# A change to a kernel

A Trainium2 kernel in Tile. Each change is traced through the code before it is run; then its result is given, and at the end why.

## The inputs

From the reference program:

~~~python
kernel_name = 'mk_prb_d2_jaxref_r4_c920f0'
~~~

The reference program's inputs, by name, type and shape:

~~~text
L0_attn_x: float32 [8, 512, 256]
L0_attn_W_in: float32 [1024, 256]
L0_attn_conv_w: float32 [512, 1, 4]
L0_attn_conv_b: float32 [512]
L0_attn_W_xproj: float32 [48, 512]
L0_attn_W_dt: float32 [512, 16]
L0_attn_b_dt: float32 [512]
L0_attn_A_log: float32 [512, 16]
L0_attn_D_param: float32 [512]
L0_attn_W_out: float32 [256, 512]
L0_ffn_w_gate: float32 [704, 256]
L0_ffn_w_up: float32 [704, 256]
L0_ffn_w_down: float32 [256, 704]
L1_attn_w_qkv: float32 [768, 256]
L1_attn_b_qkv: float32 [768]
L1_attn_w_out: float32 [256, 256]
L1_attn_b_out: float32 [256]
L1_ffn_wqkv: float32 [2, 256, 1536]
L1_ffn_q_scale: float32 [2, 64]
L1_ffn_k_scale: float32 [2, 64]
L1_ffn_wo: float32 [2, 512, 256]
L1_ffn_ln_g: float32 [2, 256]
L1_ffn_ln_b: float32 [2, 256]
L1_ffn_w1: float32 [2, 256, 1364]
L1_ffn_b1: float32 [2, 1364]
L1_ffn_w2: float32 [2, 682, 256]
L1_ffn_b2: float32 [2, 256]
~~~

## The kernel

This version passes the check below. Parts that the changes do not touch are left out, as marked.

~~~python
from contextlib import ExitStack
from itertools import chain
import concourse.bass as bass
import concourse.tile as tile
from concourse import mybir
from concourse.masks import make_identity
from concourse._compat import with_exitstack
FP = mybir.dt.float32
BF = mybir.dt.bfloat16
AF = mybir.ActivationFunctionType
ALU = mybir.AluOpType
AX = mybir.AxisListType
PSUM = bass.MemoryType.PSUM
DRAM = bass.MemoryType.DRAM
P = 128
NB, L, D = 8, 512, 256
NT = L // P
KC = D // P
DI, NS, DR = 512, 16, 16
NC = DI // P
FI = 704
FB = 88
QB = 16
NI = (FI + P - 1) // P
NH, HD, HP = 16, 16, 32
LH, LD = 8, 64
IN = LH * LD
DEPTH = 2
HID = 682
NHC = (HID + P - 1) // P
# ... lines 31 to 36 stand in the diff
    pe, dve, act, pool, sp = nc.tensor, nc.vector, nc.scalar, nc.gpsimd, nc.sync
    flip = [0]
    def evac(dst, src):
        flip[0] ^= 1
        if flip[0]:
# ... lines 42 to 89 stand in the diff
            while at * steps < (i + 1) * others:
                at += 1
                next(other, None)
        for _ in other:
            pass
    def alone(strand):
        for _ in strand:
            pass
    const = ctx.enter_context(tc.tile_pool(name="const", bufs=1))
    dram = ctx.enter_context(tc.tile_pool(name="dram", bufs=2, space=DRAM))
    ident = const.tile([P, P], FP, name="ident")
    make_identity(nc, ident)
    eps_t = const.tile([P, 1], FP, name="eps_t")
    pool.memset(eps_t, EPS)
    def load(p, src, shape, name, eng=sp):
        t = p.tile(shape, FP, name=name)
        eng.dma_start(t, src)
        return t
    def chunks(w):
        return w.rearrange("(k p) n -> p k n", p=P)
    x1_d = [dram.tile([P, NT, D], FP, tag=f"x1_{b}", bufs=1, name=f"x1_{b}") for b in range(NB)]
    with ExitStack() as s0:
        w0 = s0.enter_context(tc.tile_pool(name="w0", bufs=1))
        w1 = s0.enter_context(tc.tile_pool(name="io0", bufs=2))
        sm = s0.enter_context(tc.tile_pool(name="sm0", bufs=3))
# ... lines 115 to 128 stand in the diff
        w_xp = load(w0, chunks(a["w_xp"]), [P, NC, P], "w_xp")
        w_dt = w0.tile([RD + DR, DI], FP, name="w_dt")
        sp.dma_start(w_dt[RD:, :], a["w_dt"])
        b_dt = load(w0, a["b_dt"], [P, NC], "b_dt")
# ... lines 133 to 360 stand in the diff
        sm = s1.enter_context(tc.tile_pool(name="sm1", bufs=4, reuse_waits="tile"))
        one = s1.enter_context(tc.tile_pool(name="one1", bufs=1, reuse_waits="tile"))
        rot = s1.enter_context(tc.tile_pool(name="rot1", bufs=2, reuse_waits="tile"))
        pmm = s1.enter_context(tc.tile_pool(name="pmm1", bufs=6, space=PSUM, reuse_waits="tile"))
        po = s1.enter_context(tc.tile_pool(name="po1", bufs=2, space=PSUM, reuse_waits="tile"))
        def load_x1(b):
            t = w1.tile([P, NT, D], FP, tag="x1", name=f"x1s_{b}")
            sp.dma_start(t, x1_d[b])
            return t
        x1_first = load_x1(0)
        wq = load(w0, chunks(a["wq"]), [P, KC, D], "wq")
        wk = load(w0, chunks(a["wk"]), [P, KC, D], "wk")
        wv = load(w0, chunks(a["wv"]), [P, KC, D], "wv")
        bq = load(w0, a["bq"], [P, 4], "bq")
        bk = load(w0, a["bk"], [P, 4], "bk")
        even = load(w0, a["even"], [P, 2], "even")
        evenq = w0.tile([P, 2], FP, name="evenq")
        dve.tensor_scalar(evenq, even, 0.25, None, ALU.mult)
        dve.tensor_scalar(bq, bq, 0.25, None, ALU.mult)
        bv = load(w0, a["bv"].unsqueeze(0).to_broadcast([P, D]), [P, D], "bv")
        wao = load(w0, chunks(a["wao"]), [P, KC, D], "wao")
        bsum = load(w0, a["bao"].unsqueeze(0).to_broadcast([P, D]), [P, D], "bsum")
        b2l = rot.tile([P, L], FP, tag="rv", bufs=1, name="b2l")[:, :D]
        sp.dma_start(b2l, a["b2"][DEPTH - 1].unsqueeze(0).to_broadcast([P, D]))
        pool.tensor_tensor(bsum, bsum, b2l, ALU.add)
        nms = [w0.tile([P, 2, P], FP, name=f"nm{i}") for i in range(NT)]
        for nm in nms:
            pool.memset(nm, 0.0)
        identb = w0.tile([P, P], BF, name="identb")
        dve.tensor_copy(identb, ident)
        ones = w0.tile([P, P], FP, name="ones")
        pool.memset(ones, 1.0 / D)
        bv_t = w0.tile([P, NT, NH, HP], FP, name="bv_t")
        pool.memset(bv_t, 0.0)
        pool.memset(bv_t[:, :, :, HD : HD + 1], 1.0)
        raw = rot.tile([P, L], FP, tag="rv", bufs=1, name="raw_mask")[:, : 2 * P]
        raw = raw.rearrange("p (m n) -> p m n", n=P)
        sp.dma_start(raw, a["mask"].rearrange("m p n -> p m n"))
        msk = [w0.tile([P, 4, P], BF, name=f"mask{w}") for w in range(2)]
        for j in range(4):
            dve.tensor_copy(msk[0][:, j, :], raw[:, 1, :])
            dve.tensor_copy(msk[1][:, j, :], raw[:, j % 2, :])
        shapes = {
            "wqkv": [P, KC, 3 * IN], "tab": [P, 4, NT, LD], "wo": [P, IN // P, D],
            "wf1": [P, KC, 2 * HID], "wf2": [P, NHC, D],
        }
        lng, lnb, b1, b2c = [], [], [], []
        for l in range(DEPTH):
            lng.append(load(w0, a["lng"][l], [P, KC], f"lng{l}"))
            lnb.append(load(w0, a["lnb"][l], [P, KC], f"lnb{l}"))
            b1.append(load(w0, a["b1"][l], [P, 2, NHC], f"b1{l}"))
            b2c.append(load(w0, a["b2c"][l], [P, KC], f"b2c{l}"))
        held = {}
        def fetch(b, l, *tags):
            for tag in tags if b < NB else ():
                src = tab_d[l] if tag == "tab" else chunks(a[tag][l])
                held[tag] = one.tile(shapes[tag], FP, tag=tag, name=tag)
                sp.dma_start(held[tag], src)
        S0 = 8
        def stream(name, tag="s"):
            s = w1.tile([P, KC, L + S0], FP, tag=tag, name=name)
            pool.memset(s[:, 1, S0 - 1 : S0], 0.0)
            return s
        def shifted(s, k, t0=0, n=L):
            at = S0 + t0 - (k == 1)
            return s[:, k, at : at + n]
        def inv_sqrt(dst, src, bias=0.0):
            act.activation(dst, src, AF.Ln, bias=bias)
            act.activation(dst, dst, AF.Exp, scale=-0.5)
        def rows(g):
            return slice(g * HP, (g + 1) * HP)
        def both(x, j):
            return x.rearrange("p (j n) -> p j n", n=P)[:, 0 : j + 1 : j, :]
# ... lines 434 to 436 left out
        def proj(b):
            x1 = x1s[b] = load_x1(b) if b else x1_first
            xn = one.tile([P, NT, D], FP, tag="hn", name="xn")
            st = sm.tile([P, NT, 6], FP, tag="ln_st", bufs=2, name="ln_st")
            mv = sm.tile([P, NT, 2], FP, tag="ln_mv", bufs=2, name="ln_mv")
            rs = sm.tile([P, NT], FP, tag="ln_rs", bufs=2, name="ln_rs")
            for t in range(NT):
                dve.bn_stats(st[:, t, :], x1[:, t, :])
                dve.bn_aggr(mv[:, t, :], st[:, t, :])
            inv_sqrt(rs, mv[:, :, 1], eps_t)
            for t in range(NT):
                dve.tensor_scalar(
                    xn[:, t, :], x1[:, t, :], mv[:, t, 0:1], rs[:, t : t + 1], ALU.subtract, ALU.mult
                )
            yield
            s = ss_[b] = stream("s0", "s0")
            to_channels(xn, s[:, :, S0:], pmm, "mm")
            yield
            qt = one.tile([P, 4, L], FP, tag="bqt", name="qt")
            kt = one.tile([P, 4, L], FP, tag="bkt", name="kt")
            bs[b] = qt, kt
            for dst, wt, bias, sc in ((qt, wq, bq, evenq), (kt, wk, bk, even)):
                for j in range(KC):
                    ps = pmm.tile([P, L], FP, tag="mm", name="ps_qk")
# ... lines 461 to 465 left out
                    for e in range(2):
                        c = 2 * j + e
                        dve.tensor_scalar(
                            dst[:, c, :], ps, sc[:, e : e + 1], bias[:, c : c + 1], ALU.mult, ALU.add
                        )
                    yield
            for t in range(0, NT, 2):
                ps = pmm.tile([P, L], FP, tag="mm", name="ps_v")
# ... lines 474 to 479 left out
                for i in range(2):
                    dve.tensor_tensor(
                        bv_t[:, t + i, :, :HD], ps[:, i * D : (i + 1) * D].rearrange("p (h d) -> p h d", d=HD),
                        bv.rearrange("p (h d) -> p h d", d=HD), ALU.add,
                    )
                yield
        def smax(b, p):
            qt, kt = bs[b][:2]
            cs = (2 * p, 2 * p + 1)
            back = []
            def to_rows(w):
                pt = pmm.tile([P, L], FP, tag="mm", name="pt_nm")
                for i in range(2):
                    pe.transpose(pt[:, i * P : (i + 1) * P], nms[w][:, i, :], ident)
                qw = qt[:, cs[0] : cs[0] + 2, w * P : (w + 1) * P]
                dve.tensor_tensor(qw, qw, pt[:, : 2 * P].rearrange("p (c n) -> p c n", n=P), ALU.add)
            for w, part in ((1, cs), (2, cs), (3, cs), (0, cs[:1]), (0, cs[1:])):
                banks = [pmm.tile([P, L], FP, tag="mm", name="ps_s") for g in range(4)]
                for i, c in enumerate(part):
                    for g in range(4):
# ... lines 500 to 503 left out
                        else:
                            pe.matmul(halves(banks[g], i), q_, both(k_, w), start=True, stop=True)
                for g in range(4):
                    at = [i * P + g * HP + (1 - i) * HD for i in range(2)]
                    nm = nms[w].rearrange("p i n -> p (i n)")
                    if w == 0:
                        i = part[0] % 2
                        dve.tensor_reduce(nm[:, at[i] : at[i] + 1], banks[g], AX.X, ALU.max, negate=True)
                    else:
                        dve.tensor_reduce(
                            nm[:, at[0] : at[1] + 1 : at[1] - at[0]], banks[g].rearrange("p (i n) -> p i n", i=2),
                            AX.X, ALU.max, negate=True,
                        )
                if back:
                    to_rows(back.pop())
                if part != cs[:1]:
                    back.append(w)
                yield
            to_rows(0)
            yield
        def st(b, p):
            qt, kt = bs[b][:2]
            if p == 0:
                bs[b] += (one.tile([P, 4, L], FP, tag="bot", name="ot"),)
            ot = bs[b][2]
            late = []
            def values(c, js, pts, o):
                for i, j in enumerate(js):
                    for g in range(4):
                        h = 4 * c + g
                        v_ = bv_t[:, j, h, :]
                        dst = o[rows(g), :]
                        if j == 0:
                            pe.matmul(dst, v_, pts[g], start=True, stop=False)
                        else:
                            pe.matmul(both(dst, j), v_, halves(pts[g], i), start=False, stop=(j == NT - 1))
                if js[-1] == NT - 1:
                    evac(ot[:, c, :], o)
            for c in (2 * p, 2 * p + 1):
                for js in ((0,), (1, 2), (3,)):
                    banks = [pmm.tile([P, L], FP, tag="mm", name="ps_st") for g in range(4)]
                    n = L if js == (0,) else 2 * P * len(js)
                    for i, j in enumerate(js):
                        for g in range(4):
# ... lines 548 to 551 left out
                            else:
                                pe.matmul(halves(banks[g], i), k_, both(q_, j), start=True, stop=True)
                    pts = []
                    for g in range(4):
                        pt = rot.tile([P, L], FP, tag="pr", bufs=12, name="pt_e")
                        act.activation(pt[:, :n], banks[g][:, :n], AF.Exp)
# ... lines 558 to 566 left out
        def outer(b):
            ot, x1 = bs.pop(b)[2], x1s[b]
            for t in range(NT):
                ps = pmm.tile([P, L], FP, tag="mm", name="pt_o")
# ... lines 571 to 573 left out
                rs = sm.tile([P, NH], FP, tag="rs", name="rs")
                dve.reciprocal(rs, ph[:, :, HD])
                on = rot.tile([P, D], FP, tag="on", bufs=1, name="on")
# ... lines 577 to 581 left out
                ps = pmm.tile([P, L], FP, tag="mm", name="pt_on")
# ... lines 583 to 587 left out
                ps = pmm.tile([P, L], FP, tag="mm", name="ps_ao")
# ... lines 589 to 594 left out
        def qkv(b, l):
            tc.keep_in_program_order(act.preload_act_table_set("natural_log_exp_and_others"))
            s = ss_.pop(b)
            wqkv, tab = held["wqkv"], held["tab"]
# ... lines 599 to 602 left out
            hd = LD // 2
# ... lines 604 to 606 left out
                    pt = pmm.tile([P, L], FP, tag="mm", name="pt_qk")
# ... lines 608 to 615 left out
                    ps = pmm.tile([P, L], FP, tag="mm", name="ps_qkv")
# ... lines 617 to 628 left out
                    sq, r2 = (rot.tile([P, LH, LD], FP, tag="ht", bufs=6, name=n) for n in ("sq", "r2"))
# ... lines 630 to 646 left out
        def attn(b):
# ... lines 648 to 650 left out
            def scores(w, p):
# ... lines 652 to 655 left out
                    ps = pmm.tile([P, L], FP, tag="mm", name="ps_ls")
# ... lines 657 to 670 left out
                for r in range(2):
                    nm = sm.tile([P, 2], FP, tag="nm", name="nm")
                    rs = sm.tile([P, 2], FP, tag="lrs", bufs=6, name="lrs")
# ... lines 674 to 677 left out
                    for i in range(2):
                        at = slice(i * nk, (i + 1) * nk)
# ... lines 680 to 685 left out
            def scaled(w, p, keys, prs):
                nk = len(keys) * P
                for pr, rs in prs:
                    dve.reciprocal(rs, rs)
                    for i in range(2):
                        at = slice(i * nk, (i + 1) * nk)
                        dve.tensor_scalar(pr[:, at], pr[:, at], rs[:, i : i + 1], None, ALU.mult)
                return w, p, keys, prs
            def turn(w, p, keys, prs):
                prts = []
                for pr, rs in prs:
                    pt = pmm.tile([P, L], FP, tag="mm", name="pt")
                    n = 2 * len(keys) * P
                    for j in range(2 * len(keys)):
                        pe.transpose(pt[:, j * P : (j + 1) * P], pr[:, j * P : (j + 1) * P], ident)
                    prt = rot.tile([P, L], FP, tag="pr", bufs=12, name="prt")
                    evac(prt[:, :n], pt[:, :n])
                    prts.append(prt)
                return w, p, keys, prts
# ... lines 705 to 721 left out
            stages = [scores, scaled, turn, values]
            units = [(w, p) for w in range(NT) for p in range(2)]
            at = [None] * len(stages)
            for i in range(len(units) + len(stages) - 1):
                at = [units[i] if i < len(units) else None] + at[:-1]
# ... lines 727 to 730 left out
        def ffn(b, l):
# ... lines 732 to 735 left out
                ps = pmm.tile([P, L], FP, tag="mm", name="ps_wo")
# ... lines 737 to 745 left out
            pm = pmm.tile([P, L], FP, tag="mm", name="ps_mu")
# ... lines 747 to 751 left out
            pv = pmm.tile([P, L], FP, tag="mm", name="ps_var")
# ... lines 753 to 765 left out
            ht = []
            for c in range(NHC):
                m = min(P, HID - c * P)
                pa = pmm.tile([P, L], FP, tag="mm", name="ps_a")
                pg = pmm.tile([P, L], FP, tag="mm", name="ps_g")
# ... lines 771 to 777 left out
                ht.append(rot.tile([P, L], FP, tag="ht", bufs=6, name="ht"))
# ... lines 779 to 787 left out
                    ps = pmm.tile([P, L], FP, tag="mm", name="ps_w2")
# ... lines 789 to 801 left out
            for t in range(NT):
                cols = slice(t * P, (t + 1) * P)
                ps = pmm.tile([P, L], FP, tag="mm", name="ps_y")
# ... lines 805 to 820 left out
        for b in range(NB):
            more = b + 1 < NB
# ... lines 823 to 828 left out
def kernel(**inputs):
# ... lines 830 to 834 left out
    def cols(x):
# ... lines 836 to 848 left out
    half = np.arange(0, LD, 2, dtype=f)
# ... lines 850 to 853 left out
    scale = np.tile(base[None, :] ** ((tok - L // 2) / f(P // 2))[:, None], 2)
# ... lines 855 to 862 left out
    for at in PIECES:
# ... lines 864 to 914 left out
~~~

## The check

Each version is built for the chip and then run in the instruction-level simulator with its race detector on. The run must end, and the outputs must be finite and agree with the reference within bounds. A version can fail by a data race, a semaphore race, a deadlock, NaN or inf, wrong values, a read of memory that it has not written, or a refusal by the build. The simulator fills memory that was never written with NaN and refuses most reads of bytes that still belong to an earlier tile. Tile gives a tile its slot at its first write; tiles of one tag take their slots in the order in which the code first writes them, while other ready work may be reordered; a deadlock over slots is found when the kernel is built. The race detector takes semaphore waits and drains, with what follows from them, as order. Queue order serves between TensorE's matmuls and transposes, except in the row-tile case below; on another engine it does not order a compute instruction's write after an earlier compute instruction's read, whatever the distance. It also counts as data races, when nothing orders them, two engines on one PSUM bank and 32-partition quadrant, reads included; two matmuls from different row tiles of one tiling mode into one bank and quadrant; and two Pool instructions in which different Q7 cores both read or both write the same 16 partitions, the cores being counted from each operand's start partition. A wait on an engine's compute instruction covers its earlier compute instructions. Most reads of SBUF or PSUM bytes last written under another tensor's name are refused, padding included.

## Change 1, to the kernel above

~~~diff
--- before.py
+++ after.py
@@ -31,6 +31,13 @@
 RD, RC, PIECES = 32, 48, (0, 64, 96)
 EPS = 1e-5
 MASKED = -1e30
+class Ordered:
+    def __init__(self, tc, engine):
+        self.tc, self.engine = tc, engine
+    def __getattr__(self, name):
+        def issue(*args, **kwargs):
+            return self.tc.keep_in_program_order(getattr(self.engine, name)(*args, **kwargs))
+        return issue
 @with_exitstack
 def tile_kernel(ctx: ExitStack, tc: tile.TileContext, a: dict, out: bass.AP):
     nc = tc.nc
@@ -42,48 +49,12 @@
             dve.tensor_copy(dst, src)
         else:
             act.copy(dst, src)
-    def rsqrt(dst, var, eps):
-        act.activation(dst, var, AF.Sqrt, bias=eps)
-        dve.reciprocal(dst, dst)
-    def layernorm(x, xn, sm):
-        st = sm.tile([P, NT, 6], FP, tag="ln_st", name="ln_st")
-        mv = sm.tile([P, NT, 2], FP, tag="ln_mv", name="ln_mv")
-        rs = sm.tile([P, NT], FP, tag="ln_rs", name="ln_rs")
-        for t in range(NT):
-            dve.bn_stats(st[:, t, :], x[:, t, :])
-            dve.bn_aggr(mv[:, t, :], st[:, t, :])
-        rsqrt(rs, mv[:, :, 1], eps_t)
-        for t in range(NT):
-            dve.tensor_scalar(
-                xn[:, t, :], x[:, t, :], mv[:, t, 0:1], rs[:, t : t + 1], ALU.subtract, ALU.mult
-            )
     def to_channels(x, dst, ptr, tag="tr"):
         for k in range(KC):
             ps = ptr.tile([P, L], FP, tag=tag, name="ps_tr")
             for t in range(NT):
                 pe.transpose(ps[:, t * P : (t + 1) * P], x[:, t, k * P : (k + 1) * P], ident)
             evac(dst[:, k, :], ps)
-    def fp4(src, dst, p, f, q, sm):
-        n = f // QB
-        amax = sm.tile([P, FI // QB], FP, tag="q_amax", name="q_amax")[:p, :n]
-        sc = sm.tile([P, FI // QB], FP, tag="q_sc", name="q_sc")[:p, :n]
-        r = sm.tile([P, FI // QB], FP, tag="q_r", name="q_r")[:p, :n]
-        v = q.tile([P, FI], FP, tag="q_v", name="q_v")[:p, :f]
-        m = q.tile([P, FI], BF, tag="q_m", name="q_m")[:p, :f]
-        def blocks(x):
-            return x.rearrange("p (n b) -> p n b", b=QB)
-        def spread(x):
-            return x.unsqueeze(2).to_broadcast([p, n, QB])
-        dve.tensor_reduce(amax, blocks(src), AX.X, ALU.max, apply_absolute_value=True)
-        dve.tensor_scalar(sc, amax, 1.0 / 6.0, 1e-12, ALU.mult, ALU.max)
-        dve.reciprocal(r, sc)
-        dve.tensor_scalar(r, r, 1.0 - 2.0**-23, None, ALU.mult)
-        pool.tensor_tensor(blocks(v), blocks(src), spread(r), ALU.mult)
-        act.activation(m, v, AF.Abs, scale=2.0**22)
-        dve.tensor_scalar(m, m, (1.0 + 2.0**-7) * 2.0**22, None, ALU.max)
-        dve.tensor_tensor(v, v, m, ALU.add)
-        dve.tensor_tensor(v, v, m, ALU.subtract)
-        pool.tensor_tensor(blocks(dst), blocks(v), spread(sc), ALU.mult)
     def beside(main, other, steps, others):
         at, other = 0, iter(other)
         for i, _ in enumerate(main):
@@ -115,14 +86,16 @@
         one = s0.enter_context(tc.tile_pool(name="one0", bufs=1))
         rot = s0.enter_context(tc.tile_pool(name="rot0", bufs=3))
         q = s0.enter_context(tc.tile_pool(name="q0", bufs=2))
-        pmm = s0.enter_context(tc.tile_pool(name="pmm0", bufs=2, space=PSUM))
-        pb = s0.enter_context(tc.tile_pool(name="pb0", bufs=2, space=PSUM))
-        pda = s0.enter_context(tc.tile_pool(name="pda0", bufs=2, space=PSUM))
+        MM = 4
+        pmm = s0.enter_context(tc.tile_pool(name="pmm0", bufs=MM, space=PSUM))
+        pbu = s0.enter_context(tc.tile_pool(name="pbu0", bufs=3, space=PSUM))
         py = s0.enter_context(tc.tile_pool(name="py0", bufs=1, space=PSUM))
+        pe, dve, act, pool = (Ordered(tc, e) for e in (nc.tensor, nc.vector, nc.scalar, nc.gpsimd))
         def load_x(b):
-            t = w1.tile([P, NT, D], FP, tag="x", name=f"x_{b}")
+            t = w1.tile([P, NT, D], FP, tag="x", bufs=3, name=f"x_{b}")
             sp.dma_start(t, a["x"][b].rearrange("(t p) d -> p t d", p=P))
             return t
+        x_first = load_x(0)
         w_in = load(w0, chunks(a["w_in"]), [P, KC, 2 * DI], "w_in")
         conv_w = load(w0, a["conv_w"], [P, NC, 4], "conv_w")
         conv_b = load(w0, a["conv_b"], [P, NC], "conv_b")
@@ -133,228 +106,460 @@
         a_neg = load(w0, chunks(a["a_log"]), [P, NC, NS], "a_neg")
         d_par = load(w0, a["d_par"], [P, NC], "d_par")
         w_o = load(w0, chunks(a["w_o"]), [P, NC, D], "w_o")
-        act.activation(a_neg, a_neg, AF.Exp)
-        dve.tensor_scalar(a_neg, a_neg, -1.0, None, ALU.mult)
         sel = w0.tile([P, NS, P], BF, name="sel")
         every = w0.tile([P, NS], BF, name="every")
-        dve.tensor_copy(every, ident[:, :NS])
-        for at in PIECES[1:]:
-            dve.tensor_tensor(every, every, ident[:, at : at + NS], ALU.add)
-        for n in range(NS):
-            dve.tensor_copy(sel[:, n, :], every[:, n : n + 1].to_broadcast([P, P]))
+        def constants():
+            act.activation(a_neg, a_neg, AF.Exp)
+            dve.tensor_scalar(a_neg, a_neg, -1.0, None, ALU.mult)
+            dve.tensor_copy(every, ident[:, :NS])
+            for at in PIECES[1:]:
+                dve.tensor_tensor(every, every, ident[:, at : at + NS], ALU.add)
+            for n in range(NS):
+                dve.tensor_copy(sel[:, n, :], every[:, n : n + 1].to_broadcast([P, P]))
         w_g = w0.tile([P, KC, FI], FP, name="w_g")
         w_u = w0.tile([P, KC, FI], FP, name="w_u")
         w_d = w0.tile([P, NI, D], FP, name="w_d")
-        def inner_to_partitions(src, dst):
-            for c0, c1 in ((0, 4), (4, NI)):
+        def skewed(units, stages, every):
+            made = {}
+            stages = [s if isinstance(s, tuple) else (s, 0, 0) for s in stages]
+            for step in range((len(units) - 1) * every + len(stages)):
+                todo = [(i, stages[step - i * every]) for i in range(len(units)) if 0 <= step - i * every < len(stages)]
+                peak = held = 0
+                for _, (_, frees, takes) in todo:
+                    held += takes - frees
+                    peak = max(peak, held)
+                yield peak, held
+                for i, (f, _, _) in todo:
+                    made[i] = f(units[i], made.get(i))
+        def fp4_stages(p, f):
+            n = f // QB
+            def blocks(x):
+                return x.rearrange("p (n b) -> p n b", b=QB)
+            def spread(x):
+                return x.unsqueeze(2).to_broadcast([p, n, QB])
+            def scales(_, x):
+                amax = sm.tile([P, FI // QB], FP, tag="q_amax", name="q_amax")[:p, :n]
+                sc = sm.tile([P, FI // QB], FP, tag="q_sc", bufs=4, name="q_sc")[:p, :n]
+                r = sm.tile([P, FI // QB], FP, tag="q_r", name="q_r")[:p, :n]
+                dve.tensor_reduce(amax, blocks(x), AX.X, ALU.max, apply_absolute_value=True)
+                dve.tensor_scalar(sc, amax, 1.0 / 6.0, 1e-12, ALU.mult, ALU.max)
+                dve.reciprocal(r, sc)
+                dve.tensor_scalar(r, r, 1.0 - 2.0**-23, None, ALU.mult)
+                return x, sc, r
+            def divide(_, st):
+                x, sc, r = st
+                v = q.tile([P, FI], FP, tag="q_v", bufs=3, name="q_v")[:p, :f]
+                pool.tensor_tensor(blocks(v), blocks(x), spread(r), ALU.mult)
+                return x, sc, v
+            def magnitude(_, st):
+                m = q.tile([P, FI], BF, tag="q_m", name="q_m")[:p, :f]
+                act.activation(m, st[2], AF.Abs, scale=2.0**22)
+                return *st, m
+            def levels(_, st):
+                x, sc, v, m = st
+                dve.tensor_scalar(m, m, (1.0 + 2.0**-7) * 2.0**22, None, ALU.max)
+                dve.tensor_tensor(v, v, m, ALU.add)
+                dve.tensor_tensor(v, v, m, ALU.subtract)
+                return x, sc, v
+            def multiply(_, st):
+                x, sc, v = st
+                pool.tensor_tensor(blocks(x), blocks(v), spread(sc), ALU.mult)
+                return x
+            return [scales, divide, magnitude, levels, multiply]
+        def to_inner(dst, then=()):
+            def turn(src, c0, c1):
                 ps = pmm.tile([P, L], FP, tag="mm", name="ps_i")
                 for c in range(c0, c1):
                     n = min(P, FI - c * P)
                     pe.transpose(ps[:n, (c - c0) * P : (c - c0 + 1) * P], src[:, c * P : c * P + n], ident)
-                full = c1 - c0 - (c1 * P > FI)
-                evac(dst[:, c0 : c0 + full, :], ps[:, : full * P].rearrange("p (c n) -> p c n", n=P))
-                if c0 + full < c1:
-                    n = FI - (c1 - 1) * P
-                    evac(dst[:n, c1 - 1, :], ps[:n, full * P : (full + 1) * P])
+                return src, ps
+            def both(unit, st):
+                src, ps = st
+                out = dst(unit)
+                act.copy(out[:, :4, :], ps.rearrange("p (c n) -> p c n", n=P))
+                return out, turn(src, 4, NI)[1]
+            def last(unit, st):
+                out, ps = st
+                n = FI - (NI - 1) * P
+                act.copy(out[:, 4, :], ps[:, :P])
+                act.copy(out[:n, 5, :], ps[:n, P : 2 * P])
+                return out
+            return [(lambda _, src: turn(src, 0, 4), 0, 1), (both, 1, 1), (last, 1, 0)]
         def fp4_weights():
-            for name, dst in (("w_gate", w_g), ("w_up", w_u)):
+            def fetch(unit, _):
+                name, at = unit
+                raw = q.tile([P, FI], FP, tag="q_src", bufs=4, name="q_src")
+                if name == "w_down":
+                    sp.dma_start(raw, a[name][at * P : (at + 1) * P, :])
+                    return raw
+                raw = raw[:FB, : 2 * D]
                 src = a[name].rearrange("(j p) d -> p j d", p=FB)
-                for j in range(0, FI // FB, 2):
-                    raw = q.tile([P, FI], FP, tag="q_src", name="q_src")[:FB, : 2 * D]
-                    act.dma_start(raw.rearrange("p (j d) -> p j d", j=2), src[:, j : j + 2, :])
-                    fp4(raw, raw, FB, 2 * D, q, sm)
-                    ps = pmm.tile([P, L], FP, tag="mm", name="ps_w")
-                    for k in range(KC):
-                        for i in range(2):
-                            pe.transpose(
-                                ps[:, (2 * k + i) * FB : (2 * k + i + 1) * FB],
-                                raw[:, i * D + k * P : i * D + (k + 1) * P],
-                                ident[:FB, :FB],
-                            )
-                    evac(
-                        dst[:, :, j * FB : (j + 2) * FB],
-                        ps[:, : 4 * FB].rearrange("p (k n) -> p k n", k=KC),
-                    )
-                    yield
-            for r in range(D // P):
-                raw = q.tile([P, FI], FP, tag="q_src", name="q_src")
-                act.dma_start(raw, a["w_down"][r * P : (r + 1) * P, :])
-                fp4(raw, raw, P, FI, q, sm)
-                inner_to_partitions(raw, w_d[:, :, r * P : (r + 1) * P])
-                yield
+                sp.dma_start(raw.rearrange("p (j d) -> p j d", j=2), src[:, at : at + 2, :])
+                return raw
+            def idle(_, x):
+                return x
+            def turn(unit, raw):
+                ps = pmm.tile([P, L], FP, tag="mm", name="ps_w")
+                for k in range(KC):
+                    for i in range(2):
+                        pe.transpose(
+                            ps[:, (2 * k + i) * FB : (2 * k + i + 1) * FB],
+                            raw[:, i * D + k * P : i * D + (k + 1) * P],
+                            ident[:FB, :FB],
+                        )
+                return ps
+            def put(unit, ps):
+                name, at = unit
+                dst = w_g if name == "w_gate" else w_u
+                act.copy(
+                    dst[:, :, at * FB : (at + 2) * FB],
+                    ps[:, : 4 * FB].rearrange("p (k n) -> p k n", k=KC),
+                )
+            down = to_inner(lambda unit: w_d[:, :, unit[1] * P : (unit[1] + 1) * P])
+            units = [(name, j) for j in range(0, FI // FB, 2) for name in ("w_gate", "w_up")]
+            stages = [fetch, idle, *fp4_stages(FB, 2 * D), (turn, 0, 1), (put, 1, 0)]
+            yield from skewed(units, stages, 2)
+            units = [("w_down", r) for r in range(KC)]
+            yield from skewed(units, [fetch, idle, *fp4_stages(P, FI), *down], 3)
         tab_d = [dram.tile([P, 4, NT, LD], FP, tag=f"tab_{l}", bufs=1, name=f"tab_{l}") for l in range(DEPTH)]
         def rotary_tables():
             for l in range(DEPTH):
-                tab = one.tile([P, 4, NT, LD], FP, tag="tab", name="tab")
+                tab = one.tile([P, 4, NT, LD], FP, tag="xqt", name="tab")
                 sp.dma_start(tab, a["rotary"])
-                for i, name in ((0, "q_scale"), (2, "k_scale")):
-                    qs = sm.tile([P, LD], FP, tag="qs", bufs=2, name="qs")
-                    sp.dma_start(qs, a[name][l].unsqueeze(0).to_broadcast([P, LD]))
-                    if i == 0:
-                        dve.tensor_scalar(qs, qs, 8.0, None, ALU.mult)
-                    hd = LD // 2
-                    def by(cols):
-                        return qs[:, cols].unsqueeze(1).to_broadcast([P, NT, hd])
-                    lo, hi = slice(0, hd), slice(hd, LD)
+                qss = []
+                for name in ("q_scale", "k_scale"):
+                    qss.append(sm.tile([P, LD], FP, tag="qs", bufs=2, name="qs"))
+                    sp.dma_start(qss[-1], a[name][l].unsqueeze(0).to_broadcast([P, LD]))
+                yield 0, 0
+                yield 0, 0
+                dve.tensor_scalar(qss[0], qss[0], 8.0, None, ALU.mult)
+                hd = LD // 2
+                lo, hi = slice(0, hd), slice(hd, LD)
+                for i, qs in ((0, qss[0]), (2, qss[1])):
                     for at, cols, sc in ((i, lo, lo), (i, hi, hi), (i + 1, lo, hi), (i + 1, hi, lo)):
-                        dve.tensor_tensor(tab[:, at, :, cols], tab[:, at, :, cols], by(sc), ALU.mult)
+                        by = qs[:, sc].unsqueeze(1).to_broadcast([P, NT, hd])
+                        dve.tensor_tensor(tab[:, at, :, cols], tab[:, at, :, cols], by, ALU.mult)
+                        if cols is hi:
+                            yield 0, 0
                 sp.dma_start(tab_d[l], tab)
-                yield
-        made = {}
+                yield 0, 0
+        made, xs, u_, z_ = {}, {}, {}, {}
         def head(b):
-            x = load_x(b)
+            x = xs[b] = load_x(b) if b else x_first
+            yield 0, 0
+            yield 0, 0
+            st = sm.tile([P, NT, 6], FP, tag="ln_st", name="ln_st")
+            mv = sm.tile([P, NT, 2], FP, tag="ln_mv", name="ln_mv")
+            rs = sm.tile([P, NT], FP, tag="ln_rs", name="ln_rs")
+            for t in range(NT):
+                dve.bn_stats(st[:, t, :], x[:, t, :])
+                dve.bn_aggr(mv[:, t, :], st[:, t, :])
+                if t % 2:
+                    yield 0, 0
+            act.activation(rs, mv[:, :, 1], AF.Sqrt, bias=eps_t)
+            if b == 0:
+                constants()
+            yield 0, 0
+            dve.reciprocal(rs, rs)
             xn = w1.tile([P, NT, D], FP, tag="xn", name="xn")
-            layernorm(x, xn, sm)
+            for t in range(NT):
+                dve.tensor_scalar(
+                    xn[:, t, :], x[:, t, :], mv[:, t, 0:1], rs[:, t : t + 1], ALU.subtract, ALU.mult
+                )
+                if t % 2:
+                    yield 0, 0
             xt = w1.tile([P, KC, L], FP, tag="xt", name="xt")
-            to_channels(xn, xt, pmm, "mm")
-            yield
-            u = w1.tile([P, NC, L], FP, tag="u", name="u")
-            for c in range(NC):
+            made[b] = xn, xt
+            def turn(k, _):
+                ps = pmm.tile([P, L], FP, tag="mm", name="ps_tr")
+                for t in range(NT):
+                    pe.transpose(ps[:, t * P : (t + 1) * P], xn[:, t, k * P : (k + 1) * P], ident)
+                return ps
+            def put(k, ps):
+                act.copy(xt[:, k, :], ps)
+            yield from skewed(range(KC), [(turn, 0, 1), (put, 1, 0)], 1)
+            u = u_[b] = w1.tile([P, NC, L], FP, tag="u", name="u")
+            def project(c, _):
                 ps = pmm.tile([P, L], FP, tag="mm", name="ps_in")
                 for k in range(KC):
                     pe.matmul(
                         ps, w_in[:, k, c * P : (c + 1) * P], xt[:, k, :], start=(k == 0), stop=(k == KC - 1)
                     )
-                cv = rot.tile([P, L], FP, tag="t0", name="cv")
+                return ps
+            def tap(cv, ps, c, s):
+                dve.scalar_tensor_tensor(
+                    cv[:, s:], ps[:, : L - s], conv_w[:, c, 3 - s : 4 - s], cv[:, s:], ALU.mult, ALU.add
+                )
+            def taps01(c, ps):
+                cv = rot.tile([P, L], FP, tag="cv", name="cv")
                 dve.tensor_scalar(
                     cv, ps, conv_w[:, c, 3:4], conv_b[:, c : c + 1], ALU.mult, ALU.add
                 )
-                for s in range(1, 4):
-                    dve.scalar_tensor_tensor(
-                        cv[:, s:], ps[:, : L - s], conv_w[:, c, 3 - s : 4 - s], cv[:, s:], ALU.mult, ALU.add
-                    )
+                tap(cv, ps, c, 1)
+                return ps, cv
+            def taps23(c, st):
+                ps, cv = st
+                tap(cv, ps, c, 2)
+                tap(cv, ps, c, 3)
+                return cv
+            def silu(c, cv):
                 act.activation(u[:, c, :], cv, AF.Silu)
-                yield
+            yield from skewed(range(NC), [(project, 0, 1), taps01, (taps23, 1, 0), silu], 2)
+            yield 1, 1
             ps = pmm.tile([P, L], FP, tag="mm", name="ps_xp")
             for c in range(NC):
                 pe.matmul(ps, w_xp[:, c, :], u[:, c, :], start=(c == 0), stop=(c == NC - 1))
-            xd = w1.tile([P, L], FP, tag="xd", name="xd")
+            yield 0, -1
+            xd = w1.tile([P, L], FP, tag="xd", bufs=1, name="xd")
             act.copy(xd, ps)
             c_d = dram.tile([NS, L], FP, tag="c_d", name="c_d")
             sp.dma_start(c_d, xd[RC : RC + NS, :])
             bp = w1.tile([P, L], BF, tag="bp", name="bp")
             act.copy(bp, ps)
-            for at, more in ((PIECES[1], True), (PIECES[2], False)):
-                pool.tensor_tensor(xd[at:, :], xd[at:, :], bp[at:, :], ALU.subtract)
-                act.copy(bp[at:, :], xd[at:, :])
-            yield
+            yield 0, 0
+            def pieces():
+                for at in PIECES[1:]:
+                    pool.tensor_tensor(xd[at:, :], xd[at:, :], bp[at:, :], ALU.subtract)
+                    yield 0, 0
+                    act.copy(bp[at:, :], xd[at:, :])
+                    yield 0, 0
             delta = w1.tile([P, NC, L], FP, tag="delta", name="delta")
             du = w1.tile([P, NC, L], FP, tag="du", name="du")
-            for c in range(NC):
+            made[b] = xn, xt, bp, c_d, delta, du
+            def rank(c):
                 ps = pmm.tile([P, L], FP, tag="mm", name="ps_dt")
                 pe.matmul(ps, w_dt[RD:, c * P : (c + 1) * P], xd[RD : RD + DR, :], start=True, stop=True)
-                e = rot.tile([P, L], FP, tag="t0", name="e")
-                w = rot.tile([P, L], FP, tag="t1", name="w")
-                act.activation(e, ps, AF.Abs, bias=b_dt[:, c : c + 1])
+                return ps
+            def parts(c, e, ps):
+                act.activation(e[:, c % 2, :], ps, AF.Abs, bias=b_dt[:, c : c + 1])
                 act.activation(delta[:, c, :], ps, AF.Relu, bias=b_dt[:, c : c + 1])
+            def parts0(c0, ps):
+                e = rot.tile([P, 2, L], FP, tag="e", bufs=2, name="e")
+                parts(c0, e, ps)
+                return e, rank(c0 + 1)
+            def parts1(c0, st):
+                e, ps = st
+                parts(c0 + 1, e, ps)
                 act.activation(e, e, AF.Exp, scale=-1.0)
+                return e
+            def rests(c0, e):
+                w = du[:, c0 : c0 + 2, :]
                 dve.tensor_scalar(w, e, 1.0, None, ALU.add)
                 dve.scalar_tensor_tensor(e, w, 1.0, e, ALU.subtract, ALU.subtract)
+                return e
+            def logs(c0, e):
+                w = du[:, c0 : c0 + 2, :]
                 act.activation(w, w, AF.Ln)
-                pool.tensor_tensor(w, w, e, ALU.subtract)
-                pool.tensor_tensor(delta[:, c, :], delta[:, c, :], w, ALU.add)
-                pool.tensor_tensor(du[:, c, :], delta[:, c, :], u[:, c, :], ALU.mult)
-                yield
-            made[b] = x, xn, xt, u, bp, c_d, delta, du
+                return e
+            def sums(c0, e):
+                for i in range(2):
+                    w = du[:, c0 + i, :]
+                    pool.tensor_tensor(w, w, e[:, i, :], ALU.subtract)
+                return e
+            def deltas(i):
+                def f(c0, e):
+                    c = c0 + i
+                    pool.tensor_tensor(delta[:, c, :], delta[:, c, :], du[:, c, :], ALU.add)
+                    pool.tensor_tensor(du[:, c, :], delta[:, c, :], u[:, c, :], ALU.mult)
+                    return e
+                return f
+            rest = pieces()
+            stages = [
+                (lambda c0, _: rank(c0), 0, 1), (parts0, 1, 1), (parts1, 1, 0),
+                rests, logs, sums, deltas(0), deltas(1),
+            ]
+            for need in skewed(range(0, NC, 2), stages, 2):
+                next(rest, None)
+                yield need
         def ffn(b):
-            x, xn = made[b][:2]
-            xs = sums[b] = w1.tile([P, NT, D], FP, tag="xs", name="xs")
-            xq = one.tile([P, NT, D], FP, tag="xq", name="xq")
-            for t in range(0, NT, 2):
-                fp4(
-                    xn[:, t : t + 2, :].rearrange("p t d -> p (t d)"),
-                    xq[:, t : t + 2, :].rearrange("p t d -> p (t d)"),
-                    P, 2 * D, q, sm,
-                )
-                yield
+            x, xn = xs[b], made[b][0]
+            def first(i, _):
+                return xn[:, 2 * i : 2 * i + 2, :].rearrange("p t d -> p (t d)")
+            scales, *stages = fp4_stages(P, 2 * D)
+            yield from skewed(range(2), [lambda i, _: scales(i, first(i, _)), *stages], 1)
             xqt = one.tile([P, KC, L], FP, tag="xqt", name="xqt")
-            to_channels(xq, xqt, pmm, "mm")
-            for t in range(NT):
-                h = q.tile([P, FI], FP, tag="q_src", name="h")
-                n = FI // 2
-                for half in range(2):
-                    cols = slice(half * n, (half + 1) * n)
-                    pg = pmm.tile([P, L], FP, tag="mm", name="ps_g")
-                    for k in range(KC):
-                        pe.matmul(
-                            pg[:, :n], xqt[:, k, t * P : (t + 1) * P], w_g[:, k, cols],
-                            start=(k == 0), stop=(k == KC - 1),
-                        )
-                    pu = pmm.tile([P, L], FP, tag="mm", name="ps_u")
-                    for k in range(KC):
-                        pe.matmul(
-                            pu[:, :n], xqt[:, k, t * P : (t + 1) * P], w_u[:, k, cols],
-                            start=(k == 0), stop=(k == KC - 1),
-                        )
-                    act.activation(h[:, cols], pg[:, :n], AF.Silu)
-                    dve.tensor_tensor(h[:, cols], h[:, cols], pu[:, :n], ALU.mult)
-                yield
-                fp4(h, h, P, FI, q, sm)
-                yield
-                ht = q.tile([P, NI, P], FP, tag="ht", name="ht")
-                inner_to_partitions(h, ht)
+            def turn_x(k, _):
+                ps = pmm.tile([P, L], FP, tag="mm", name="ps_tr")
+                for t in range(NT):
+                    pe.transpose(ps[:, t * P : (t + 1) * P], xn[:, t, k * P : (k + 1) * P], ident)
+                return ps
+            def put_x(k, ps):
+                act.copy(xqt[:, k, :], ps)
+            yield from skewed(range(KC), [(turn_x, 0, 1), (put_x, 1, 0)], 1)
+            n = FI // 2
+            def product(t, w, cols):
+                ps = pmm.tile([P, L], FP, tag="mm", name="ps_gu")
+                for k in range(KC):
+                    pe.matmul(
+                        ps[:, :n], xqt[:, k, t * P : (t + 1) * P], w[:, k, cols],
+                        start=(k == 0), stop=(k == KC - 1),
+                    )
+                return ps
+            def gate_up(half):
+                cols = slice(half * n, (half + 1) * n)
+                def gate(t, h):
+                    return h, product(t, w_g, cols)
+                def up(t, st):
+                    h, ps = st
+                    act.activation(h[:, cols], ps[:, :n], AF.Silu)
+                    return h, product(t, w_u, cols)
+                def both(t, st):
+                    h, ps = st
+                    dve.tensor_tensor(h[:, cols], h[:, cols], ps[:, :n], ALU.mult)
+                    return h
+                return gate, up, both
+            def down(t, ht):
                 ps = pmm.tile([P, L], FP, tag="mm", name="ps_d")
                 for c in range(NI):
                     m = min(P, FI - c * P)
                     pe.matmul(
                         ps[:, :D], ht[:m, c, :], w_d[:m, c, :], start=(c == 0), stop=(c == NI - 1)
                     )
-                dve.tensor_tensor(xs[:, t, :], x[:, t, :], ps[:, :D], ALU.add)
-                yield
-        def scan(b):
-            x, xn, xt, u, bp, c_d, delta, du = made[b]
-            for c0 in range(0, NC, 2):
-                ys = [py.tile([P, L], FP, tag=f"y{i}", name=f"y{i}") for i in range(2)]
-                for n in range(NS):
-                    cb = rot.tile([P, L], FP, tag="cb", name="cb")
-                    sp.dma_start(cb, c_d[n].unsqueeze(0).to_broadcast([P, L]))
-                    bb = pb.tile([P, L], FP, tag="bb", name="bb")
-                    pe.matmul(bb, sel[:, n, :], bp, start=True, stop=True)
-                    hs = [rot.tile([P, L], FP, tag="h", bufs=6, name="hh") for i in range(2)]
-                    for i in range(2):
-                        dve.tensor_tensor(hs[i], du[:, c0 + i, :], bb, ALU.mult)
-                    for i in range(2):
-                        c = c0 + i
-                        da = pda.tile([P, L], FP, tag="da", name="da")
-                        act.activation(da, delta[:, c, :], AF.Exp, scale=a_neg[:, c, n : n + 1])
-                        hh = hs[i]
-                        dve.tensor_tensor_scan(hh, da, hh, 0.0, ALU.mult, ALU.add)
-                        pool.tensor_tensor(hh, hh, cb, ALU.mult)
-                        pe.matmul(ys[i], ident, hh, start=(n == 0), stop=(n == NS - 1))
-                    yield
-                for i in range(2):
-                    c = c0 + i
-                    ps = pmm.tile([P, L], FP, tag="mm", name="ps_z")
-                    for k in range(KC):
-                        pe.matmul(
-                            ps, w_in[:, k, DI + c * P : DI + (c + 1) * P], xt[:, k, :],
-                            start=(k == 0), stop=(k == KC - 1),
-                        )
-                    z = rot.tile([P, L], FP, tag="t1", name="z")
-                    act.activation(z, ps, AF.Silu)
-                    dve.scalar_tensor_tensor(
-                        u[:, c, :], u[:, c, :], d_par[:, c : c + 1], ys[i], ALU.mult, ALU.add
-                    )
-                    pool.tensor_tensor(u[:, c, :], u[:, c, :], z, ALU.mult)
-                yield
-            xs = sums.pop(b)
-            for t in range(NT):
+                return ps
+            def add(t, ps):
+                dve.tensor_tensor(x[:, t, :], x[:, t, :], ps[:, :D], ALU.add)
+            def begin(t, _):
+                return gate0(t, q.tile([P, FI], FP, tag="q_src", bufs=4, name="h"))
+            (gate0, up0, both0), (gate1, up1, both1) = gate_up(0), gate_up(1)
+            stages = [
+                (begin, 0, 1), (up0, 1, 1), (lambda t, st: gate1(t, both0(t, st)), 1, 1), (up1, 1, 1), (both1, 1, 0),
+                *fp4_stages(P, FI),
+                *to_inner(lambda t: q.tile([P, NI, P], FP, tag="ht", name="ht")), (down, 0, 1), (add, 1, 0),
+            ]
+            yield from skewed(range(NT), stages, 5)
+            done(b)
+        left = {}
+        def done(b):
+            left[b] = left.get(b, 2) - 1
+            if left[b] == 0:
+                act.dma_start(x1_d[b], xs.pop(b))
+        def output(b):
+            u, x = u_[b], xs[b]
+            def multiply(t, _):
                 ps = pmm.tile([P, L], FP, tag="mm", name="ps_o")
                 for c in range(NC):
                     pe.matmul(
                         ps[:, :D], u[:, c, t * P : (t + 1) * P], w_o[:, c, :],
                         start=(c == 0), stop=(c == NC - 1),
                     )
-                dve.tensor_tensor(xs[:, t, :], xs[:, t, :], ps[:, :D], ALU.add)
-            act.dma_start(x1_d[b], xs)
-        sums = {}
+                return ps
+            def add(t, ps):
+                dve.tensor_tensor(x[:, t, :], x[:, t, :], ps[:, :D], ALU.add)
+            yield from skewed(range(NT), [(multiply, 0, 1), (add, 1, 0)], 1)
+            done(b)
+        STEPS = NC * NS // 2
+        decays, spreads, hs, cs, ys = {}, {}, {}, {}, {}
+        def at(g):
+            b, s = divmod(g, STEPS)
+            c, n = divmod(s, NS // 2)
+            return b, c, 2 * n
+        def fetch_c(g):
+            b, c, n = at(g)
+            cs[g] = rot.tile([P, 2, L], FP, tag="cb", bufs=3, name="cb")
+            sp.dma_start(cs[g], made[b][3][n : n + 2, :].unsqueeze(0).to_broadcast([P, 2, L]))
+        def decay(g):
+            b, c, n = at(g)
+            decays[g] = []
+            for i in range(2):
+                da = rot.tile([P, L], FP, tag="da", bufs=4, name="da")
+                act.activation(da, made[b][4][:, c, :], AF.Exp, scale=a_neg[:, c, n + i : n + i + 1])
+                decays[g].append(da)
+        def spread_b(g, i):
+            b, c, n = at(g)
+            bu = pbu.tile([P, L], FP, tag="bu", name="bu")
+            pe.matmul(bu, sel[:, n + i, :], made[b][2], start=True, stop=True)
+            spreads.setdefault(g, []).append(bu)
+        def scan(g, i):
+            b, c, n = at(g)
+            if i == 0:
+                hs[g] = rot.tile([P, 2, L], FP, tag="h", bufs=3, name="hh")
+            bu = spreads[g][i]
+            dve.tensor_tensor(bu, made[b][5][:, c, :], bu, ALU.mult)
+            dve.tensor_tensor_scan(hs[g][:, i, :], decays[g][i], bu, 0.0, ALU.mult, ALU.add)
+        def times_c(g):
+            pool.tensor_tensor(hs[g], hs[g], cs.pop(g), ALU.mult)
+        def sum_states(g):
+            b, c, n = at(g)
+            if n == 0:
+                ys[b, c] = py.tile([P, L], FP, tag="y", name="y")
+            for i in range(2):
+                pe.matmul(
+                    ys[b, c], ident, hs[g][:, i, :], start=(n + i == 0), stop=(n + i == NS - 1)
+                )
+            del hs[g], decays[g], spreads[g]
+        def z_part(b, c, part):
+            if part == 0:
+                ps = z_[b, c] = pmm.tile([P, L], FP, tag="mm", name="ps_z")
+                xt = made[b][1]
+                for k in range(KC):
+                    pe.matmul(
+                        ps, w_in[:, k, DI + c * P : DI + (c + 1) * P], xt[:, k, :],
+                        start=(k == 0), stop=(k == KC - 1),
+                    )
+            elif part == 1:
+                z = rot.tile([P, L], FP, tag="z", bufs=2, name="z")
+                act.activation(z, z_[b, c], AF.Silu)
+                z_[b, c] = z
+            elif part == 2:
+                u = u_[b][:, c, :]
+                dve.scalar_tensor_tensor(u, u, d_par[:, c : c + 1], ys.pop((b, c)), ALU.mult, ALU.add)
+            else:
+                u = u_[b][:, c, :]
+                pool.tensor_tensor(u, u, z_.pop((b, c)), ALU.mult)
         for _ in head(0):
             pass
+        total = NB * STEPS
+        fetch_c(0)
+        fetch_c(1)
+        decay(0)
+        spread_b(0, 0)
+        spread_b(0, 1)
+        starts = {}
+        def start(g, strand):
+            starts.setdefault(g, []).append(strand)
         for b in range(NB):
-            rest = [ffn(b)] + ([head(b + 1)] if b + 1 < NB else [])
-            if b == 0:
-                rest = [fp4_weights(), *rest, rotary_tables()]
-            beside(scan(b), chain(*rest), 34, 24 if b else 36)
+            g = b * STEPS
+            start(g + 18 if b == 0 else g + 6 if b == 1 else g - 4, (ffn, b))
+            if b + 1 < NB:
+                start(g, (head, b + 1))
+            start(g + STEPS + 4, (output, b))
+        start(0, (fp4_weights,))
+        start(STEPS + 20, (rotary_tables,))
+        active, held = {}, 0
+        g = 0
+        while g < total or active or any(s >= g for s in starts):
+            for f, *args in starts.pop(g, []):
+                active[f(*args)] = 0, 0
+            now = g < total
+            gates = {g - (b * NC + c + 1) * (NS // 2) : (b, c) for b in range(NB) for c in range(NC)}
+            if now:
+                if g + 2 < total:
+                    fetch_c(g + 2)
+                if g + 1 < total:
+                    decay(g + 1)
+                    spread_b(g + 1, 0)
+            if 2 in gates:
+                z_part(*gates[2], 2)
+            if now:
+                scan(g, 0)
+            if 0 <= g - 1 < total:
+                times_c(g - 1)
+            for part, d in ((3, 3), (1, 1), (0, 0)):
+                if d in gates:
+                    z_part(*gates[d], part)
+            for s, (peak, kept) in list(active.items()):
+                if held + peak < MM:
+                    held += kept
+                    active[s] = next(s, None)
+                    if active[s] is None:
+                        del active[s]
+            if now:
+                scan(g, 1)
+            if 0 <= g - 2 < total:
+                sum_states(g - 2)
+            if g + 1 < total:
+                spread_b(g + 1, 1)
+            g += 1
     with ExitStack() as s1:
         w0 = s1.enter_context(tc.tile_pool(name="w1", bufs=1, reuse_waits="tile"))
         w1 = s1.enter_context(tc.tile_pool(name="io1", bufs=2, reuse_waits="tile"))
~~~

### Trace

1. Hunks in order.
- `Ordered` wraps an engine in `keep_in_program_order`.
- `rsqrt`, `layernorm` and `fp4` are removed and return as stages.
- PSUM pools become `pmm` 4, `pbu` 3, `py` 1. PE, DVE, ACT and Pool are ordered; `sp` is not. Tag `x` gets 3 slots.
- `constants()` moves into `head(0)`. `skewed` yields bank needs, then runs a step.
- `tab` moves to tag `xqt` in pool `one` (`bufs=1`).
- `ffn` quantizes `xn` in place and adds into `x`.
- New tags `cv`, `e`, `da`, `z` in SBUF and `bu`, `y` in PSUM; `cb` and `h` are widened. A loop over `g` interleaves all strands, 32 steps per batch.

2. Does PSUM fit? 4 + 3 + 1 tiles of 2 KiB are 8 banks of 8. Strands advance only when `held + peak < MM`, so they hold at most 3 `mm` banks. The fourth serves `ps_z`, written at gate 0 and read at gate 1.

3. Does SBUF fit? Bytes per partition, small tiles rounded to 32:
- const 544; `w0` 38336.
- `w1`: x 12288, xn 8192, xt 8192, u 16384, xd 2048, bp 2048, delta 16384, du 16384, total 81920.
- `one` 4096.
- `rot`: 6144 + 8192 + 12288 + 8192 + 12288 + 4096 = 51200.
- `q`: 11264 + 8448 + 2816 + 6144 = 28672; `sm` 2912.

The sum is 207680. The Trainium skill's "SBUF — State Buffer" gives about 208 KiB usable, which leaves about 5100 bytes spare.

4. Are the new operands legal? `dve.tensor_tensor(bu, made[b][5][:, c, :], bu, ALU.mult)` has one PSUM input and writes fp32 to PSUM. The scan reads `decays` from SBUF and `bu` from PSUM, again one PSUM input. The Trainium skill's "PSUM — Partial Sum Buffer" allows VectorE one PSUM tensor input and 4-byte writes. `times_c` on Pool touches only `hs` and `cs`, both SBUF.

5. Scan slots. `y` for the next channel is first written by `sum_states(g - 2)` at gate 2. `z_part(..., 2)` reads the old `y` earlier in that same `g`, so one slot suffices. `bu`: at `spread_b(g + 1, 0)` the tiles (g,0) and (g,1) are live, making three; `spread_b(g + 1, 1)` follows both scans. `da` has 2 + 2 live of 4. `hs[g]` is written while g-1 and g-2 are live: three of three.

6. `q_src` in the weights: unit i is fetched at step 2i and last read by `turn` at 2i+7. Unit i+4 is fetched at 2i+8, into a slot just freed.

7. Is `delta` ready in time? Without stalls `head` started at g0 runs `project` steps at +11..+20, the `ps_xp` matmul at +21, and the last `skewed` at +24..+33. `deltas(0)` of unit 0 is at +30, and `decay(32)` is emitted at g = 31. For `head(1)` the steps with peak 1 meet at most one weights or `ffn` bank, so none stalls and the read follows the write. Later batches have no slack here; they are not traced.

8. Timeline of `ffn` from g0, without stalls. The five quantizing stages over two units run at +1..+6. `turn_x`/`put_x` run at +7..+9, and `act.copy(xqt[:, k, :], ps)` first writes `xqt` at +8. Main step k runs at +10+k. The last read of `xqt` is `product(t, w_u, cols)` in `up1` for t = 3: step 3·5 + 3 = 18, so +28. `ffn(0)` starts at 18, `ffn(1)` at 38, `ffn(2)` at 60.

9. Do `ffn(0)` and `ffn(1)` overlap on the single `xqt` slot? The stalls, run by hand:
- g = 41: `ffn(0)` step 13 needs 1 bank, with itself, `head(2)` and `output(0)` holding 3. It stalls one step.
- g = 44: step 15 takes 2 banks and `head(2)` holds 1, so held is 3.
- g = 45: held stays 3; `turn_x` of `ffn(1)` stalls.
- g = 46: step 17 frees a bank, and `turn_x` runs.
- g = 47: `ffn(0)` step 18 reads `xqt` for the last time; `ffn(1)`, later in `active`, first writes its `xqt`.

The hand-over is in order. `ffn(1)` then owns the slot from g = 47 to its step 18, at g = 67 or later.

10. Where does `tab` fall? `start(STEPS + 20, (rotary_tables,))` is g = 52. The first `next` runs `tab = one.tile([P, 4, NT, LD], FP, tag="xqt", name="tab")` and `sp.dma_start(tab, a["rotary"])`. This first write comes after that of `ffn(1)`'s `xqt` in the code, and the tag has one slot. The DMA gets the slot only after the matmuls emitted at g ≥ 67. The DMA itself is unordered and could be placed late.

11. Can its consumers be placed late too? After two `yield 0, 0`, at g = 54, `dve.tensor_tensor(tab[:, at, :, cols], tab[:, at, :, cols], by, ALU.mult)` is issued through the ordered `dve`. Steps with peak 0 never stall, since held is at most 3. The chain:
- That DVE instruction waits for the `tab` DMA.
- The DMA waits for the release of `xqt`, which needs the `up1` matmuls for t = 3.
- Those matmuls follow `sum_states(54)`, emitted at g = 56, in PE's kept order.
- `sum_states(54)` reads `hs[54]`, which needs `times_c(54)` and `scan(54, 1)`.
- `scan(54, 1)` is emitted after the strand loop at g = 54, behind the `tab` multiply on DVE.

The chain returns to its start.

12. Does a bank path close the cycle as well? Main steps 7 to 18 of `ffn(1)` come after g = 54. They take far more than four `mm` tiles, and several are freed only by DVE lines such as `dve.tensor_tensor(h[:, cols], h[:, cols], ps[:, :n], ALU.mult)`, which also stand behind the blocked instruction. A miscount of a few steps in step 9 leaves g = 52 inside the range 47 to 67.

13. Remaining places. `constants()` writes `a_neg` and `sel` in `head(0)`, before `decay(0)` and `spread_b(0, 0)`. `w_g` and `w_u` are complete at g = 23, before `begin` at 28. `w_d` is complete near 36, before `down` at 42. `last` writes `out[:n, 5, :]` for 64 rows and `down` reads `ht[:m, c, :]` with m = 64. `done(b)` stores `x` after both `ffn` and `output` have added to it.

14. Weighing. Space fits and the operands are legal. The slot cycle of steps 10 and 11 comes from the emitted order, so it holds on every schedule, provided `keep_in_program_order` holds each engine to the order of the code, as its name states. A deadlock over slots is found at build, ahead of any value fault that the thin slack of step 7 could cause. The forecast is a deadlock on the `xqt` slot between `tab` and `ffn(1)`.

Verdict before the run: it deadlocks (chance of passing: 9 in 100).

### Result

The version deadlocked.

~~~text
DeadlockException: Deadlock detected!
Tile qs_2266 (needed by I-2267, InstDMACopy from kernel.py::232) is waiting for a slot of tag 'qs' (without tag= or offset=, a tile's tag is its name) of pool 'sm0' (bufs=2); all of that tag's slots are held by qs_2008, qs_2010.
Tile x_3_2468 (needed by I-2469, InstDMACopy from kernel.py::96) is waiting for a slot of tag 'x' of pool 'io0' (bufs=3); all of that tag's slots are held by x_0_102, x_1_296, x_2_1305.
Tile xqt_1744 (needed by I-1837, InstTensorCopy from kernel.py::39) is waiting for a slot of tag 'xqt' (without tag= or offset=, a tile's tag is its name) of pool 'one0' (bufs=1); all of that tag's slots are held by xqt_1047.
Tile ps_z_1861 (needed by I-1862, InstMatmult from kernel.py::39) is waiting for a slot of tag 'mm' of pool 'pmm0' (bufs=4); all of that tag's slots are held by ps_gu_1802, ps_in_1834, ps_tr_1809, ps_tr_1838.
Tile cb_1914 (needed by I-1915, InstDMACopy from kernel.py::459) is waiting for a slot of tag 'cb' (without tag= or offset=, a tile's tag is its name) of pool 'rot0' (bufs=3); all of that tag's slots are held by cb_1820, cb_1849, cb_1875.
If the tiles on a line above must be live at the same time, raise bufs= for their tag or give some of them another tag.
  line 1116, in kernel: with tile.TileContext(nc) as tc:
~~~

## Trying a fix

The message's `xqt_1744` is `ffn(1)`'s tile, first written by the ACT copy I-1837; `ffn(0)` still holds the one slot as `xqt_1047`. Step 9 of the trace has this hand-over wrong. At g = 47 `ffn(0)`, `head(2)` and `ffn(1)` hold one bank each. Main step 18 of `ffn(0)` has peak 1, since `down` for t = 1 takes a bank in the same step as `up1` for t = 3, so `held + peak < MM` stalls it until g = 49. `put_x` has peak 0 and is emitted at 47. The later `up1` Silu stands behind that copy on ordered ACT. `ps_z_1861` at g = 48 and the `cb` wait follow. Steps 10 and 11 find the same slip for `tab`. Both need a second slot; the shared pool supplies it, while a separate `tab` tag besides would exceed SBUF.

~~~diff
--- before.py
+++ after.py
@@ -84,5 +84,5 @@
         w1 = s0.enter_context(tc.tile_pool(name="io0", bufs=2))
         sm = s0.enter_context(tc.tile_pool(name="sm0", bufs=3))
-        one = s0.enter_context(tc.tile_pool(name="one0", bufs=1))
+        one = s0.enter_context(tc.tile_pool(name="one0", bufs=2))
         rot = s0.enter_context(tc.tile_pool(name="rot0", bufs=3))
         q = s0.enter_context(tc.tile_pool(name="q0", bufs=2))
~~~

`ffn(1)` takes the second slot at g = 47. `ffn(0)` last reads at 49, before `tab` is loaded at 52; the second `tab`, at 59, reuses the slot of the first, stored at 58, and is itself stored at 65, before `ffn(2)` writes at 68. SBUF rises by 4096 to 211776 bytes of about 212800, a thin margin. The store of `x_0` at 60 precedes its reuse. The ordered engine names also reach the second part, whose left-out lines could hide another fault. Chance of passing: 77 in 100.

The patched version passed the check.

The run confirms that the build now orders the instructions and the check passes, though not on a chip. It does not test `xqt` and `tab` apart, so the cure for `tab` rests on the count. The patch cures the fault: the overlap stays, for 4096 bytes per partition. "Both need a second slot" is too strong: `ffn(1)` could be held before `turn_x` until the last `up1` of `ffn(0)`, with `tab` moved elsewhere.

## Why change 1 failed

The rule that decides: on engines kept in program order, the last read of a tile must not depend on work emitted behind the first write that waits for its slot; emitting that read before the write is the plain way to ensure this. Tile supplies the first half, since a tile waits while all slots of its tag are held; `Ordered` supplies the second, since nothing behind that write on its engine can pass it. The old kernel had the same single slot but emitted each `ffn` whole, batch by batch.

On a chip. The build stops while the instructions are being ordered, so no program exists and nothing reaches a chip.

The trace in hindsight. The trace reached the deadlock by a wrong cause: it blamed `tab` against `ffn(1)`, while the message names two `xqt` tiles. Step 9 asked the deciding question and miscounted. "g = 47: `ffn(0)` step 18 reads `xqt` for the last time" and "The hand-over is in order" are false. So is "`ffn(1)` then owns the slot from g = 47": its tile never gets the slot. Step 14 inherits the wrong pair. The cycle of steps 10 to 12 starts at g = 52, after this block, and no run shows it alone; the patched version gives both pairs a second slot. Step 14's doubt is settled: `keep_in_program_order` binds. The slack that step 7 left untraced for later batches did no harm in the patched version.

To carry over. When strands are interleaved under a bank budget on engines kept in program order, recompute each step's peak with all units of that step. Then check, for each tag and with stalls included, that the last read of a tile is emitted before the first write that needs its slot, or depends on nothing behind that write.
